# A change to a kernel

A Trainium2 kernel in Tile. Each change is traced through the code before it is run; then its result is given, and at the end why.

## The inputs

From the reference program:

~~~python
kernel_name = 'mk_adj_ffn_d2_adj_256_08e486'
~~~

The reference program's inputs, by name, type and shape:

~~~text
x: float32 [4096, 256]
adj: int32 [4096, 4096]
L0_gnn_W: float32 [4, 256, 64]
L0_gnn_a1: float32 [4, 64]
L0_gnn_a2: float32 [4, 64]
L0_ffn_ln_w: float32 [256]
L0_ffn_ln_b: float32 [256]
L0_ffn_W: float32 [256, 256]
L0_ffn_b: float32 [256]
L1_gnn_t: float32 []
L1_gnn_W1: float32 [4, 256, 64]
L1_gnn_a1: float32 [4, 128]
L1_gnn_W2: float32 [4, 256, 64]
L1_gnn_a2: float32 [4, 128]
L1_ffn_router_w1: float32 [256, 128]
L1_ffn_router_b1: float32 [128]
L1_ffn_router_w2: float32 [128, 6]
L1_ffn_router_b2: float32 [6]
L1_ffn_expert_w1: float32 [6, 256, 256]
L1_ffn_expert_b1: float32 [6, 256]
L1_ffn_expert_w2: float32 [6, 256, 256]
L1_ffn_expert_b2: float32 [6, 256]
L1_ffn_expert_w3: float32 [6, 256, 256]
L1_ffn_expert_b3: float32 [6, 256]
~~~

## The kernel

This version passes the check below. Parts that the changes do not touch are left out, as marked.

~~~python
import functools
import math
from contextlib import ExitStack
import concourse.bass as bass
import concourse.tile as tile
from concourse import mybir
from concourse.masks import make_identity
from concourse._compat import with_exitstack
F32 = mybir.dt.float32
BF16 = mybir.dt.bfloat16
F16 = mybir.dt.float16
I32 = mybir.dt.int32
AF = mybir.ActivationFunctionType
OP = mybir.AluOpType
AX = mybir.AxisListType
PSUM = bass.MemoryType.PSUM
DRAM = bass.MemoryType.DRAM
P = 128
C = 256
KC = C // P
H = 4
D = C // H
E = 6
G = 4
EPS = 1e-5
LEAK = 0.2
FFN_STEPS = 30
DV = D + 1
BIG = 2.0**60
SCALE = 2.0**-4
LOW = 2.0**11
TINY = 1e-30
def bcast_rows(ap, n=P):
    return bass.AP(tensor=ap.tensor, offset=ap.offset, ap=[[0, n]] + [list(x) for x in ap.ap])
@with_exitstack
def gnn_ffn_kernel(ctx: ExitStack, tc: tile.TileContext, a: dict, out: bass.AP):
    nc = tc.nc
    x, adj = a["x"], a["adj"]
    N = x.shape[0]
    NT = N // P
    NG = NT // G
    GR = G * P
    NJ = NT // 2
    const = ctx.enter_context(tc.tile_pool(name="const", bufs=1))
    keep = ctx.enter_context(tc.tile_pool(name="keep", bufs=1))
    stream = ctx.enter_context(tc.tile_pool(name="stream", bufs=4))
    dram = ctx.enter_context(tc.tile_pool(name="dram", bufs=1, space=DRAM))
    ident = const.tile([P, P], F32, name="ident")
    make_identity(nc, ident)
    ident16 = const.tile([P, P], BF16, name="ident16")
    nc.gpsimd.tensor_copy(ident16, ident)
    mone = const.tile([P, 1], F32, name="mone")
    nc.gpsimd.memset(mone, -1.0)
    ones = const.tile([2 * H, P], F32, name="ones")
    nc.gpsimd.memset(ones, 1.0)
    lnscale = const.tile([P, 1], F32, name="lnscale")
    nc.gpsimd.memset(lnscale, math.log(SCALE * LOW))
    mhalf = const.tile([P, G], F32, name="mhalf")
    nc.gpsimd.memset(mhalf, -0.5)
    edges = dram.tile([NT, P, N], BF16, name="edges")
    fd = dram.tile([2 * H, N], F32, name="fd")
    x1d = dram.tile([N, C], F32, name="x1d")
    x2d = dram.tile([N, C], F32, name="x2d")
    h1d = dram.tile([N, C], F32, name="h1d")
    x3d = dram.tile([N, C], F32, name="x3d")
    def rows_of(t, g):
        return t[g * GR : (g + 1) * GR, :].rearrange("(r p) c -> p r c", p=P)
    ahead = {}
    def rows_in():
        return stream.tile([P, G * C], F32, name="rows")
    def load_ahead(src, g, view=rows_of):
        t = rows_in().rearrange("p (r c) -> p r c", c=C)
        nc.sync.dma_start(t, view(src, g))
        ahead[g] = t
    def over_std(pool, src):
        st = pool.tile([P, G, 6], F32, name="ln_st")
        mv = pool.tile([P, G, 2], F32, name="ln_mv")
        for r in range(G):
            nc.vector.bn_stats(st[:, r, :], src[:, r, :])
        for r in range(G):
            nc.vector.bn_aggr(mv[:, r, :], st[:, r, :])
        rstd = pool.tile([P, G], F32, name="ln_rstd")
        nc.vector.tensor_scalar(rstd, mv[:, :, 1], EPS, None, op0=OP.add)
        nc.gpsimd.tensor_tensor(rstd, rstd, mhalf, OP.pow)
        return rstd, mv
    def transposed(psum, src, name="tp"):
        ps = psum.tile([P, KC, GR], F32, name=name)
        for k in range(KC):
            for r in range(G):
                nc.tensor.transpose(ps[:, k, r * P : (r + 1) * P], src[:, r, k * P : (k + 1) * P], ident)
        return ps
    def turned(q):
        return q % 8 in (1, 4, 6)
    sign = const.tile([P, NT], F32, name="sign")
    nc.gpsimd.memset(sign, 1.0)
    for q in range(NJ):
        if turned(q):
            nc.gpsimd.memset(sign[:, 2 * q : 2 * q + 2], -1.0)
    mean = const.tile([P, P], F32, name="mean")
    nc.gpsimd.memset(mean, 1.0 / C)
    def weights(tag, W, a_src, a_dst, norm):
        w = keep.tile([P, KC, C + 2 * H], F32, name=f"{tag}_w")
        def load(pool):
            for k in range(KC):
                nc.scalar.dma_start(
                    w[:, k, :C].rearrange("p (h o) -> p h o", h=H),
                    W[:, k * P : (k + 1) * P, :].rearrange("h p o -> p h o"),
                )
            ab = pool.tile([P, 2, H, D], F32, name=f"{tag}_ab")
            nc.scalar.dma_start(ab[:, 0], bcast_rows(a_src))
            nc.scalar.dma_start(ab[:, 1], bcast_rows(a_dst))
            return ab
        def make(pool, small_ps, ab):
            prod = pool.tile([P, 2, H, D], F32, name="prod")
            for k in range(KC):
                wk = w[:, k, :C].rearrange("p (h o) -> p h o", h=H)
                for s in range(2):
                    nc.vector.tensor_tensor(prod[:, s], wk, ab[:, s], OP.mult)
                nc.vector.tensor_reduce(
                    w[:, k, C:].rearrange("p (s h) -> p s h", s=2), prod, axis=AX.X, op=OP.add
                )
            if norm:
                pt = small_ps()[:, : C + 2 * H]
                for k in range(KC):
                    nc.tensor.matmul(pt, mean, w[:, k, :], start=(k == 0), stop=(k == KC - 1))
                for k in range(KC):
                    nc.vector.tensor_tensor(w[:, k, :], w[:, k, :], pt, OP.subtract)
        return w, (load, make)
    def attention(tag, src, norm, w, others, chunks, first, finish, following):
        starts = [sum(chunks[:c]) for c in range(len(chunks))]
        CM = max(chunks)
        with ExitStack() as scope:
            lay = scope.enter_context(tc.tile_pool(name=f"{tag}_lay", bufs=1))
            vals = lay.tile([P, NT, H, 2, 2, DV], F16, name="vals")
            r = lay.tile([P, NT, H], F32, name="r")
            f2b = lay.tile([P, NT, H], F32, name="f2b")
            hs = lay.tile([P, 1, H, DV], F32, name="hs")
            mask = scope.enter_context(tc.tile_pool(name=f"{tag}_mask", bufs=4))
            fpool = scope.enter_context(tc.tile_pool(name=f"{tag}_f", bufs=2))
            end = None if first else scope.enter_context(tc.tile_pool(name=f"{tag}_end", bufs=1))
            masks, arow, f1b = {}, {}, {}
            def load_f1(c, h):
                n0, w = starts[c] * P, chunks[c] * P
                f1b[c, h] = fpool.tile([P, CM * P], F32, name="f1b")
                nc.sync.dma_start(f1b[c, h][:, :w], bcast_rows(fd[h, n0 : n0 + w]))
            def load_mask(c, g):
                n0, w = starts[c] * P, chunks[c] * P
                m = masks[c, g] = mask.tile([P, 8, CM * P], BF16, name="m")
                nc.sync.dma_start(
                    m[:, :, :w], edges[g * 8 : (g + 1) * 8, :, n0 : n0 + w].rearrange("j p n -> p j n")
                )
            def load_rows(c, j):
                nt = chunks[c]
                arow[c, j] = rows_in().bitcast(BF16).rearrange("p (t n) -> p t n", n=2 * P)
                nc.gpsimd.dma_start(
                    arow[c, j][:, :nt, :],
                    adj[starts[c] * P : (starts[c] + nt) * P, j * P : (j + 2) * P].rearrange("(t p) n -> p t n", p=P),
                )
            def turn(pool, c, j):
                nt = chunks[c]
                tp = pool.tile([P, 8 * P], BF16, name="tp_m")
                for t in range(nt):
                    nc.tensor.transpose(
                        tp[:, t * P : (t + 1) * P], arow[c, j - j % 2][:, t, (j % 2) * P : (j % 2 + 1) * P], ident16
                    )
                return tp
            def to_mask(dst, tp, c, j):
                w = chunks[c] * P
                if turned(j // 2):
                    nc.vector.tensor_scalar(dst[:, :w], tp[:, :w], 0.0, -1.0, op0=OP.is_le, op1=OP.add)
                else:
                    nc.vector.tensor_scalar(dst[:, :w], tp[:, :w], 0.0, None, op0=OP.is_gt)
            def first_masks(pool, j):
                g = j // 8
                if j % 8 == 0:
                    masks[0, g] = mask.tile([P, 8, CM * P], BF16, name="m")
                for jj in (j, j + 1):
                    to_mask(masks[0, g][:, jj % 8, :], turn(pool, 0, jj), 0, jj)
                if j % 8 == 6:
                    w = chunks[0] * P
                    nc.sync.dma_start(
                        edges[g * 8 : (g + 1) * 8, :, :w].rearrange("j p n -> p j n"), masks[0, g][:, :, :w]
                    )
            with ExitStack() as ps:
                prep = ps.enter_context(tc.tile_pool(name=f"{tag}_prep", bufs=1))
                work = ps.enter_context(tc.tile_pool(name=f"{tag}_pw", bufs=2))
                ps_t = ps.enter_context(tc.tile_pool(name=f"{tag}_ppt", bufs=1, space=PSUM))
                ps_s = ps.enter_context(tc.tile_pool(name=f"{tag}_pps", bufs=1, space=PSUM))
                ps_h = ps.enter_context(tc.tile_pool(name=f"{tag}_pph", bufs=1, space=PSUM))
                ps_m = ps.enter_context(tc.tile_pool(name=f"{tag}_ppm", bufs=1, space=PSUM))
                xs = prep.tile([P, KC, NG], F32, name="xs")
                fs = prep.tile([P, NT, 2 * H], F32, name="fs")
                mb = prep.tile([P, 1, H], F32, name="mb")
                rows, xTs, halves, stds = {}, {}, {}, {}
                def small_ps():
                    return ps_s.tile([P, 512], F32, name="sp")
                def load(g):
                    if g in ahead:
                        rows[g] = ahead.pop(g)
                    elif first:
                        rows[g] = work.tile([P, G, C], F32, name="t", bufs=3)
                        nc.sync.dma_start(rows[g], rows_of(src, g))
                    else:
                        load_ahead(src, g)
                        rows[g] = ahead.pop(g)
                def columns(g):
                    n = rows[g]
                    if norm:
                        stds[g] = over_std(work, n)[0]
                    pt = transposed(ps_t, n)
                    xT = xTs[g] = work.tile([P, KC, GR], F32, name="xT")
                    if norm:
                        nc.scalar.copy(xT, pt)
                    else:
                        for k in range(KC):
                            nc.scalar.activation(
                                xT[:, k, :], pt[:, k, :], AF.Identity, accum_out=xs[:, k, g : g + 1]
                            )
                def greatest():
                    fm = prep.tile([P, 2 * H], F32, name="fm")
                    nc.vector.tensor_reduce(fm, fs[:, :G, :].rearrange("p t s -> p s t"), axis=AX.X, op=OP.max)
                    pt = small_ps()
                    nc.tensor.transpose(pt[: 2 * H, :P], fm, ident)
                    fx = prep.tile([2 * H, 1], F32, name="fx")
                    nc.vector.tensor_reduce(fx, pt[: 2 * H, :P], axis=AX.X, op=OP.max)
                    dm = prep.tile([2 * H, 2 * H], F32, name="dm")
                    nc.vector.tensor_scalar(dm, ident[: 2 * H, : 2 * H], fx, None, op0=OP.mult)
                    pt = small_ps()
                    nc.tensor.matmul(pt[:, : 2 * H], ones, dm, start=True, stop=True)
                    nc.vector.tensor_copy(mb[:, 0, :], pt[:, H : 2 * H])
                def products(g):
                    xT = xTs.pop(g)
                    phs = []
                    for i in range(G):
                        if i % 2 == 0:
                            phs.append(ps_h.tile([P, 2, 512], F32, name=f"ph{i // 2}"))
                        for k in range(KC):
                            nc.tensor.matmul(
                                phs[-1][:, i % 2, : C + 2 * H],
                                xT[:, k, i * P : (i + 1) * P],
# ... lines 241 to 245 left out
                    for i, ph in enumerate(phs):
                        t = g * G + 2 * i
                        f = ph[:, :, C : C + 2 * H]
                        if norm:
# ... lines 250 to 252 left out
                            )
                        else:
                            nc.vector.tensor_copy(fs[:, t : t + 2, :], f)
                    if g == 0:
                        greatest()
                    gm = work.tile([P, G, H], F32, name="gm")
                    nc.vector.tensor_tensor(gm, fs[:, at, H:], mb.to_broadcast([P, G, H]), OP.subtract)
                    bd = work.tile([P, 2, G, H], F32, name="bd")
# ... lines 261 to 265 left out
                    nc.tensor.transpose(
                        pt[: G * 2 * H, :P], fs[:, at, :].rearrange("p t s -> p (t s)"), ident
                    )
                    n = rows.pop(g)
                    if norm:
                        for k in range(KC):
                            for i in range(G):
                                nc.tensor.matmul(
                                    pt[:, P + k : P + k + 1],
                                    n[:, i, k * P : (k + 1) * P],
# ... lines 276 to 280 left out
                    rt = work.tile([G * 2 * H, P], F32, name="rt")
                    nc.scalar.copy(rt, pt[: G * 2 * H, :P])
                    nc.sync.dma_start(
                        fd[:, g * GR : (g + 1) * GR].rearrange("s (t p) -> t s p", p=P), rt
                    )
                    if (g + 1) * G == -(-chunks[0] // G) * G:
                        load_f1(0, 0)
                    b = bd
                    if norm:
                        b = work.tile([P, 2, G, H], F32, name="b")
                        nc.gpsimd.tensor_tensor(
                            b, bd, stds.pop(g)[:, None, :, None].to_broadcast([P, 2, G, H]), OP.mult
                        )
                    return phs, bd, b
                def upper(g, phs, bd, b):
                    at = slice(g * G, (g + 1) * G)
                    vs = []
                    for part in range(2):
                        v = halves[g, part] = work.tile([P, G, H, DV], F32, name="v", bufs=4)
                        nc.gpsimd.tensor_copy(v[:, :, :, D : D + 1], bd[:, part, :, :, None])
                        vs.append(v)
                    for i, ph in enumerate(phs):
                        for part in range(2):
                            nc.vector.tensor_tensor(
                                vs[part][:, 2 * i : 2 * i + 2, :, :D],
                                ph[:, :, :C].rearrange("p i (h o) -> p i h o", h=H),
                                b[:, part, 2 * i : 2 * i + 2, :, None].to_broadcast([P, 2, H, D]),
                                OP.mult,
                            )
                    for part in range(2):
                        nc.scalar.activation(vals[:, at, :, part, 0, :], vs[part], AF.Copy, scale=1.0 / LOW)
                def lower(g):
                    at = slice(g * G, (g + 1) * G)
                    for part in range(2):
                        nc.vector.scalar_tensor_tensor(
                            vals[:, at, :, part, 1, :].rearrange("p t h c -> p (t h) c"),
                            vals[:, at, :, part, 0, :].rearrange("p t h c -> p (t h) c"),
                            -LOW,
                            halves.pop((g, part)).rearrange("p t h c -> p (t h) c"),
                            op0=OP.mult,
                            op1=OP.add,
                        )
                if first:
                    for j in range(0, 6, 2):
                        load_rows(0, j)
                load(0)
                load(1)
                if not first:
                    load_mask(0, 0)
                made_masks = 0
                late = [functools.partial(make, prep, small_ps, get(prep)) for get, make in others]
                if late:
                    late.pop(0)()
                for g in range(NG + 2):
                    if g + 2 < NG:
# ... lines 336 to 346 left out
                    if first:
                        for _ in range(2 if g in (1, 2, 3, 4, 5, 6) else 1):
                            if made_masks < NT:
                                first_masks(ps_m, made_masks)
                                if made_masks + 6 < NT:
                                    load_rows(0, made_masks + 6)
                                made_masks += 2
                    elif g in (2, 4, 6):
                        load_mask(0, g // 2)
                    if g in (3, 5) and late:
                        late.pop(0)()
                if first:
                    assert made_masks == NT
                nc.vector.tensor_tensor(r, fs[:, :, :H], mb.to_broadcast([P, NT, H]), OP.add)
                nc.scalar.activation(r, r, AF.Exp, scale=1.0 - LEAK)
                xt = prep.tile([P, KC], F32, name="xt")
                nc.vector.tensor_reduce(xt, xs, axis=AX.X, op=OP.add)
                xsb = prep.tile([P, KC, P], F32, name="xsb")
                nc.gpsimd.tensor_copy(xsb, xt[:, :, None].to_broadcast([P, KC, P]))
                pt = small_ps()
                for k in range(KC):
                    nc.tensor.matmul(pt[:, :C], xsb[:, k, :], w[:, k, :C], start=(k == 0), stop=(k == KC - 1))
                nc.scalar.activation(
                    hs[:, 0, :, :D], pt[:, :C].rearrange("p (h o) -> p h o", h=H), AF.Copy, scale=TINY
                )
                nc.gpsimd.memset(hs[:, 0, :, D : D + 1], TINY * N)
            if first:
                end = scope.enter_context(tc.tile_pool(name=f"{tag}_end", bufs=1))
                made = scope.enter_context(tc.tile_pool(name=f"{tag}_made", bufs=2))
            work = scope.enter_context(tc.tile_pool(name=f"{tag}_work", bufs=2))
            ps_o = scope.enter_context(tc.tile_pool(name=f"{tag}_pso", bufs=1, space=PSUM))
            ps_m = scope.enter_context(tc.tile_pool(name=f"{tag}_psm", bufs=1, space=PSUM)) if first else None
            units = [(c, h, q) for c in range(len(chunks)) for h in range(H) for q in range(NJ)]
            steps, accs = {}, {}
            def step_of(c, h, q):
                w = chunks[c] * P
                st = steps[c, h, q] = work.tile([P, 2, CM * P], BF16, name="st", bufs=3)
                for s in range(2):
                    nc.scalar.activation(
                        st[:, s, :w], f1b[c, h][:, :w], AF.Relu, bias=f2b[:, 2 * q + s, h : h + 1], scale=BIG
                    )
            def sums(c, h):
                u = end.tile([P, CM, 2, DV], F32, name="u")
                for i0, n, acc in accs.pop((c, h)):
                    both = acc[:, :n, : 4 * DV].rearrange("p i (b s c) -> p i b s c", b=2, s=2)
                    lo = end.tile([P, 4, 2, DV], F32, name="lo", bufs=2)
                    nc.scalar.activation(lo[:, :n], both[:, :, :, 1, :], AF.Copy, scale=1.0 / LOW)
                    nc.vector.tensor_tensor(u[:, i0 : i0 + n], both[:, :, :, 0, :], lo[:, :n], OP.add)
                return u
            def close(c, h, u):
                nt, t0 = chunks[c], starts[c]
                v = u[:, :, 0, :]
                nc.vector.tensor_tensor(
                    v[:, :nt], v[:, :nt], r[:, t0 : t0 + nt, h : h + 1].to_broadcast([P, nt, DV]), OP.mult
                )
                nc.vector.tensor_tensor(v[:, :nt], v[:, :nt], u[:, :nt, 1, :], OP.add)
                yield
                nc.vector.tensor_tensor(v[:, :nt], v[:, :nt], hs[:, :, h, :].to_broadcast([P, nt, DV]), OP.add)
                z = end.tile([P, CM, 1], F32, name="z", bufs=2)
                nc.vector.reciprocal(z[:, :nt], v[:, :nt, D : D + 1])
                o = v[:, :, :D]
                nc.vector.tensor_tensor(o[:, :nt], v[:, :nt, :D], z[:, :nt].to_broadcast([P, nt, D]), OP.mult)
                e = end.tile([P, CM, D], F32, name="e")
                nc.scalar.activation(e[:, :nt], o[:, :nt], AF.Exp)
                yield
                finish(t0, nt, h, o[:, :nt], e[:, :nt], end)
            todo = []
            def make(c):
                n0, w = starts[c] * P, chunks[c] * P
                load_rows(c, 0)
                load_rows(c, 2)
                for j in range(NT):
                    if j % 2 == 0:
                        st = made.tile([P, 2, CM * P], BF16, name="ms")
                        if j + 4 < NT:
                            load_rows(c, j + 4)
                    tp = turn(ps_m, c, j)
                    yield
                    to_mask(st[:, j % 2, :], tp, c, j)
                    if j % 2 == 1:
                        nc.sync.dma_start(
                            edges[j - 1 : j + 1, :, n0 : n0 + w].rearrange("j p n -> p j n"), st[:, :, :w]
                        )
                    if j < NT - 4:
                        yield
            step_of(*units[0])
            closing, making = None, None
            for at, (c, h, q) in enumerate(units):
                nt, w = chunks[c], chunks[c] * P
                if q == 0 and h == 0 and first and c + 1 < len(chunks):
                    making = make(c + 1)
                if q == 4 and at + NJ < len(units):
                    load_f1(*units[at + NJ - 4][:2])
                if at + 1 < len(units):
                    step_of(*units[at + 1])
                m = masks[c, q // 4][:, 2 * (q % 4) : 2 * (q % 4) + 2, :w]
                st = steps.pop((c, h, q))
                m1 = work.tile([P, 2, CM * P], BF16, name="m1", bufs=3)
                nc.vector.tensor_tensor(
                    m1[:, :, :w], st[:, :, :w], m, OP.logical_and if turned(q) else OP.min
                )
                if not turned(q):
                    m2 = work.tile([P, 2, CM * P], BF16, name="m2")
                    nc.vector.tensor_tensor(m2[:, :, :w], m, m1[:, :, :w], OP.subtract)
                if making is not None:
                    next(making, None)
                if q == 0:
                    if at:
                        pc, ph_ = units[at - 1][:2]
                        closing = close(pc, ph_, sums(pc, ph_))
                    half = [4, nt - 4] if nt > 6 else [nt // 2, nt - nt // 2]
                    accs[c, h] = [
                        (0, half[0], ps_o.tile([P, 4, 512], F32, name="acc0")),
                        (half[0], half[1], ps_o.tile([P, CM - 4, 512], F32, name="acc1")),
                    ]
                elif q in (2, 4, 6) and closing is not None:
                    next(closing, None)
                for k in range(2):
                    for s in range(2):
# ... lines 466 to 468 left out
                        for i in range(n):
                            rows = slice((i0 + i) * P, (i0 + i + 1) * P)
                            if turned(q):
                                ops = [(m1, slice(0, 4 * DV)), (m, slice(2 * DV, 4 * DV))]
                            else:
                                ops = [(m1, slice(0, 2 * DV)), (m2, slice(2 * DV, 4 * DV))]
                            for n_, (lhs, cols) in enumerate(ops):
                                nc.tensor.matmul(
                                    acc[:, i, cols],
                                    lhs[:, s, rows],
                                    v[:, cols],
                                    start=(j == 0 and n_ == 0),
                                    stop=(j == NT - 1 and n_ == 1),
                                    skip_group_check=True,
                                )
                if h == H - 1 and q % 4 == 3 and c + 1 < len(chunks):
                    load_mask(c + 1, q // 4)
                if at == len(units) - 8:
                    for g in range(3):
                        load_ahead(*following[:1], g, *following[1:])
# ... lines 489 to 491 left out
    def to_rows(dst, src=None):
        def finish(t, n, h, u, e, work):
            def block(x):
                return x[t * P : (t + n) * P, h * D : (h + 1) * D].rearrange("(r p) d -> p r d", p=P)
            if src is None:
                nc.vector.tensor_scalar(u, u, 0.0, -1.0, op0=OP.max, op1=OP.add)
            else:
                old = work.tile([P, 8, D], F32, name="old")
                nc.sync.dma_start(old[:, :n], block(src))
                nc.vector.scalar_tensor_tensor(u, u, 0.0, old[:, :n], op0=OP.max, op1=OP.add)
            nc.vector.scalar_tensor_tensor(e, e, 1.0, u, op0=OP.min, op1=OP.add)
            nc.sync.dma_start(block(dst), e)
        return finish
    w0, make = weights("g0", a["L0_gnn_W"], a["L0_gnn_a1"], a["L0_gnn_a2"], True)
    gw, makers = [], []
    for n in range(2):
        av = a[f"L1_gnn_a{n + 1}"]
        for got, to in zip(weights(f"g{n + 1}", a[f"L1_gnn_W{n + 1}"], av[:, :D], av[:, D:], not n), (gw, makers)):
            to.append(got)
    attention("g0", x, True, w0, [make, *makers], [4, 7, 7, 7, 7], True, to_rows(x1d, x), [x1d])
    with ExitStack() as scope:
        one = scope.enter_context(tc.tile_pool(name="f_one", bufs=1))
        wT = one.tile([P, KC, C], F32, name="wT")
        bias = one.tile([P, C], F32, name="bias")
        last = one.tile([P, C], F32, name="last")
        y = one.tile([P, NT, C], F32, name="y")
        work = scope.enter_context(tc.tile_pool(name="f_work", bufs=3))
        small = scope.enter_context(tc.tile_pool(name="f_small", bufs=6))
        x1 = {}
        def load(g):
            if g not in ahead:
                load_ahead(x1d, g)
            x1[g] = ahead.pop(g)
        def init(g):
            t = x1.pop(g)
            rstd, mv = over_std(small, t)
            rs = small.tile([P, G], F32, name="rs")
            nc.vector.tensor_scalar(rs, rstd, 100.0, None, op0=OP.mult)
            nm = small.tile([P, G], F32, name="nm")
            nc.vector.scalar_tensor_tensor(nm, mv[:, :, 0], -1.0, rs, op0=OP.mult, op1=OP.mult)
            for r in range(G):
                nc.scalar.activation(
                    y[:, g * G + r, :], t[:, r, :], AF.Identity, scale=rs[:, r : r + 1], bias=nm[:, r : r + 1]
                )
        load(0)
        load(1)
        with tc.tile_pool(name="f_prep", bufs=1) as prep, tc.tile_pool(name="f_pps", bufs=1, space=PSUM) as pps:
            ln = prep.tile([2 * KC, P], F32, name="ln")
            nc.scalar.dma_start(ln[:KC], a["L0_ffn_ln_w"].rearrange("(k p) -> k p", p=P))
            nc.scalar.dma_start(ln[KC:], a["L0_ffn_ln_b"].rearrange("(k p) -> k p", p=P))
            wr = prep.tile([P, KC, C], F32, name="wr")
# ... lines 543 to 545 left out
            ps = pps.tile([P, 2 * KC], F32, name="ps_ln")
            nc.tensor.transpose(ps, ln, ident[: 2 * KC, : 2 * KC])
            lnT = prep.tile([P, 2 * KC], F32, name="lnT")
            nc.vector.tensor_scalar(lnT, ps, 100.0, None, op0=OP.mult)
            lbb = prep.tile([P, KC, P], F32, name="lbb")
            nc.vector.tensor_copy(lbb, lnT[:, KC:, None].to_broadcast([P, KC, P]))
            ps = pps.tile([P, KC, C], F32, name="ps_w")
            for k in range(KC):
                for o in range(KC):
                    nc.tensor.transpose(ps[:, k, o * P : (o + 1) * P], wr[:, o, k * P : (k + 1) * P], ident)
            raw = prep.tile([P, KC, C], F32, name="raw")
            nc.vector.tensor_copy(raw, ps)
            ps = pps.tile([P, C], F32, name="ps_b")
            for k in range(KC):
                nc.tensor.matmul(ps, lbb[:, k, :], raw[:, k, :], start=(k == 0), stop=(k == KC - 1))
            nc.vector.scalar_tensor_tensor(bias, bias, 100.0, ps, op0=OP.mult, op1=OP.add)
            nc.vector.tensor_scalar(last, bias, -100.0, None, op0=OP.add)
            for k in range(KC):
                nc.vector.tensor_scalar(raw[:, k, :], raw[:, k, :], lnT[:, k : k + 1], None, op0=OP.mult)
            ps = pps.tile([P, C], F32, name="ps_m")
            for k in range(KC):
                nc.tensor.matmul(ps, mean, raw[:, k, :], start=(k == 0), stop=(k == KC - 1))
            for k in range(KC):
                nc.vector.tensor_tensor(wT[:, k, :], raw[:, k, :], ps, OP.subtract)
        ps_t = scope.enter_context(tc.tile_pool(name="f_pst", bufs=2, space=PSUM))
        ps_o = scope.enter_context(tc.tile_pool(name="f_pso", bufs=2, space=PSUM))
        th, zs, rs, zT = {}, {}, {}, {}
        units = FFN_STEPS * NG
        for at in range(units + 4):
# ... lines 575 to 581 left out
            if at < units:
                g = at % NG
                th[at] = work.tile([P, G, C], F32, name="th")
# ... lines 585 to 588 left out
            if 0 <= at - 1 < units:
                z = zs[at - 1] = work.tile([P, G, C], F32, name="z", bufs=4)
                nc.scalar.activation(z, th.pop(at - 1), AF.Silu, scale=0.01)
                rs[at - 1] = over_std(small, z)[0]
            if 0 <= at - 3 < units:
# ... lines 594 to 596 left out
                po = ps_o.tile([P, G, C], F32, name="po")
# ... lines 598 to 623 left out
            if 0 <= at - 2 < units:
                zT[at - 2] = work.tile([P, KC, GR], F32, name="zT")
                nc.scalar.copy(zT[at - 2], pt)
    RH = a["L1_ffn_router_w1"].shape[1]
# ... lines 628 to 633 left out
    NB = 1 + 2 * KC * E
# ... lines 635 to 642 left out
    def runs_of(t, g):
        return t[g * GR : (g + 1) * GR, :].rearrange("(p r) c -> p r c", r=G)
# ... lines 645 to 656 left out
    with ExitStack() as scope:
        TR = 2 * P
        T = 2 * N // TR + E - 1
        T2 = 2 * T
        one = scope.enter_context(tc.tile_pool(name="m_one", bufs=1))
        bT = one.tile([P, NB], F32, name="bT")
        acc = one.tile([P, NT, C], F32, name="acc")
        ws = one.tile([P, 2, NT], F32, name="ws")
        bsel = one.tile([P, T, 2 * KC], F32, name="bsel")
        expert = one.tile([P, T], I32, name="expert")
        dest = one.tile([P, T2], I32, name="dest")
        source = one.tile([P, T2], I32, name="source")
        ew = [one.tile([P, E, KC, C], F32, name=f"ew{i}") for i in range(3)]
        b3 = one.tile([P, E, C], F32, name="b3")
        nd = dram.tile([N, C], F32, name="nd")
        yd = dram.tile([2 * N + T * TR, C], F32, name="yd")
        with ExitStack() as rs:
            work = rs.enter_context(tc.tile_pool(name="r_work", bufs=2))
            rone = rs.enter_context(tc.tile_pool(name="r_one", bufs=1))
            psum = rs.enter_context(tc.tile_pool(name="r_ps", bufs=1, space=PSUM))
            ps_t = rs.enter_context(tc.tile_pool(name="r_pst", bufs=2, space=PSUM))
            def bank(name):
                return psum.tile([P, 512], F32, name=name)
# ... lines 680 to 682 left out
            lg = rone.tile([P, NT, E], F32, name="lg")
            rows, stds, fTs, rhs = {}, {}, {}, {}
            for g in range(NG + 2):
# ... lines 686 to 690 left out
                if 2 <= g:
# ... lines 692 to 695 left out
                    rh = rhs[g - 2] = work.tile([RH, GR], F32, name="rh")
                    nc.scalar.activation(rh, ps[:RH], AF.Relu, bias=bT[:RH, 0:1])
                if 1 <= g <= NG:
# ... lines 699 to 701 left out
                    nmr = work.tile([P, G], F32, name="nmr")
                    nc.vector.scalar_tensor_tensor(nmr, mv[:, :, 0], -1.0, rstd, op0=OP.mult, op1=OP.mult)
                    n = work.tile([P, G, C], F32, name="n")
# ... lines 705 to 709 left out
                    fT = fTs[u] = work.tile([P, KC, GR], F32, name="fT")
# ... lines 711 to 731 left out
            def numbers(name, pattern, base, step, dtype=F32):
                shape = [P] + [n for _, n in pattern]
                ti = rone.tile(shape, I32, name=f"{name}_i")
                nc.gpsimd.iota(ti, pattern=[list(x) for x in pattern], base=base, channel_multiplier=step)
                tf = rone.tile(shape, dtype, name=name)
                nc.gpsimd.tensor_copy(tf, ti)
                return tf
            HB = NT // 2
# ... lines 740 to 742 left out
            code = rone.tile([P, 2, NT, 2], F16, name="code")
# ... lines 744 to 748 left out
            before = rone.tile([P, P], F32, name="before")
# ... lines 750 to 753 left out
            before16 = rone.tile([P, P], BF16, name="before16")
            nc.gpsimd.tensor_copy(before16, before)
            all16 = rone.tile([P, P], BF16, name="all16")
            nc.gpsimd.memset(all16, 1.0)
            def over(t, n=NT, m=E):
                return t[:, :, None].to_broadcast([P, n, m])
            def best(src, name):
                t = rone.tile([P, NT], F32, name=name)
                nc.vector.tensor_reduce(t, src, axis=AX.X, op=OP.max)
                return t
            nc.vector.tensor_tensor(lg, lg, over(best(lg, "lmax")), OP.subtract)
            nc.scalar.activation(lg, lg, AF.Exp)
            tot = rone.tile([P, NT], F32, name="tot")
# ... lines 767 to 769 left out
            order = rone.tile([P, NT, E], F32, name="order")
            for e in range(E):
                nc.gpsimd.memset(order[:, :, e : e + 1], float(E - e))
            hot = rone.tile([P, 2, NT, E], F32, name="hot")
# ... lines 774 to 782 left out
            any_ = rone.tile([P, E, NT], BF16, name="any")
            nc.vector.tensor_tensor(any_.rearrange("p e t -> p t e"), hot[:, 0], hot[:, 1], OP.add)
            upto = rone.tile([P, E, NT], BF16, name="upto")
            below = rone.tile([P, E, NT], BF16, name="below")
# ... lines 787 to 794 left out
            ends = rone.tile([P, 2, E], F32, name="ends")
            nc.vector.tensor_copy(ends, psb[:, : 2 * E].rearrange("p (s e) -> p s e", s=2))
            count = rone.tile([P, E], F32, name="count")
            nc.vector.tensor_tensor(count, ends[:, 1], ends[:, 0], OP.subtract)
            many = rone.tile([P, E, N // TR], F32, name="many")
# ... lines 800 to 807 left out
            tiles = rone.tile([P, E], F32, name="tiles")
            nc.vector.tensor_reduce(tiles, many, axis=AX.X, op=OP.add)
            first = rone.tile([P, E], F32, name="first")
            nc.vector.tensor_tensor_scan(first, tiles, tiles, 0.0, OP.add, OP.max)
            nc.vector.tensor_tensor(first, first, tiles, OP.subtract)
            shift = rone.tile([P, E], F32, name="shift")
            nc.vector.scalar_tensor_tensor(shift, first, float(TR), ends[:, 0], op0=OP.mult, op1=OP.subtract)
            at_ = rone.tile([P, E, NT], F32, name="at_")
# ... lines 816 to 818 left out
            mine = rone.tile([P, 2, NT, E], F32, name="mine")
            for i in range(2):
                nc.vector.tensor_tensor(mine[:, i], hot[:, i], at_.rearrange("p e t -> p t e"), OP.mult)
            pos = rone.tile([P, 2, NT], F32, name="pos")
            nc.vector.tensor_reduce(pos, mine, axis=AX.X, op=OP.add)
            posi = rone.tile([P, 2, NT], I32, name="posi")
            nc.vector.tensor_copy(posi, pos)
            nc.vector.tensor_scalar(posi, posi, 7, None, op0=OP.arith_shift_right)
            hi = rone.tile([P, 2, NT], F16, name="hi")
            nc.vector.tensor_copy(hi, posi)
            lo = rone.tile([P, 2, NT], F16, name="lo")
            nc.vector.scalar_tensor_tensor(lo, hi, -float(P), pos, op0=OP.mult, op1=OP.add)
            psi = bank("ps_r")
            for b in range(2 * NT // HB):
                i, t0 = b // 2, b % 2 * HB
                here = slice(t0, t0 + HB)
                ohl = work.tile([P, P, HB], F16, name="ohl")
# ... lines 836 to 838 left out
                ohh = work.tile([P, T2, HB], F32, name="ohh")
# ... lines 840 to 852 left out
            lst = rone.tile([P, T2, 2], F32, name="lst")
            nc.vector.tensor_copy(lst, psi[:, : 2 * T2].rearrange("p (n w) -> p n w", w=2))
            none = rone.tile([P, T2], F32, name="none")
            nc.vector.scalar_tensor_tensor(none, lst[:, :, 1], 0.0, place, op0=OP.is_equal, op1=OP.mult)
            df = rone.tile([P, T2], F32, name="df")
            nc.vector.scalar_tensor_tensor(df, lst[:, :, 1], float(GR), lst[:, :, 0], op0=OP.mult, op1=OP.add)
            nc.vector.scalar_tensor_tensor(df, df, -float(GR), none, op0=OP.add, op1=OP.add)
            sf = rone.tile([P, T2], F32, name="sf")
# ... lines 861 to 864 left out
            seen = rone.tile([P, T, E - 1], F32, name="seen")
# ... lines 866 to 871 left out
            ex = rone.tile([P, T], F32, name="ex")
            nc.vector.tensor_reduce(ex, seen, axis=AX.X, op=OP.add)
            nc.vector.tensor_copy(expert, ex)
            ohe = rone.tile([P, T, E], F32, name="ohe")
# ... lines 876 to 878 left out
            sel = rone.tile([P, T, 2 * KC, E], F32, name="sel")
# ... lines 880 to 892 left out
        work = scope.enter_context(tc.tile_pool(name="m_work", bufs=3))
        ps_t = scope.enter_context(tc.tile_pool(name="m_pst", bufs=2, space=PSUM))
        ps_h = scope.enter_context(tc.tile_pool(name="m_psh", bufs=2, space=PSUM))
        ps_o = scope.enter_context(tc.tile_pool(name="m_pso", bufs=2, space=PSUM))
        rows, xT, hT, which, held = {}, {}, {}, {}, {}
        scatters = []
        def gather(i):
            rows[i] = work.tile([P, 2, C], F32, name="gx", bufs=4)
            for r in range(2):
                nc.gpsimd.indirect_dma_start(
                    out=rows[i][:, r, :],
                    out_offset=None,
                    in_=nd[:, :],
                    in_offset=bass.IndirectOffsetOnAxis(ap=source[:, 2 * i + r : 2 * i + r + 1], axis=0),
                )
        def turn(i):
            src = rows.pop(i)
            pt = ps_t.tile([P, KC, TR], F32, name="pt")
            for k in range(KC):
                for r in range(2):
                    nc.tensor.transpose(pt[:, k, r * P : (r + 1) * P], src[:, r, k * P : (k + 1) * P], ident)
            xT[i] = work.tile([P, KC, TR], F32, name="xT")
            nc.vector.tensor_copy(xT[i], pt)
        def fetch(i):
            which[i] = nc.values_load(
                expert[0:1, i : i + 1],
                engines=[mybir.EngineType.PE, mybir.EngineType.DVE, mybir.EngineType.Activation],
                min_val=0,
                max_val=E - 1,
                skip_runtime_bounds_check_because="a count of E - 1 comparisons",
            )
            held[i] = []
            for layer, copy in enumerate((nc.vector.tensor_copy, nc.scalar.copy)):
                held[i].append(work.tile([P, KC, C], F32, name=f"w{layer}"))
                copy(held[i][layer], ew[layer][:, bass.DynSlice(which[i], 1)].rearrange("p o k c -> p (o k) c"))
        def hidden(i, layer, src):
            ph = ps_h.tile([P, KC, TR], F32, name=f"ph{layer}")
# ... lines 930 to 939 left out
            hT[i] = work.tile([P, KC, TR], F32, name=f"h{layer}")
# ... lines 941 to 946 left out
        def result(i):
            src = hT.pop(i)
            po = ps_o.tile([P, 2, C], F32, name="po")
# ... lines 950 to 959 left out
            y = work.tile([P, 2, C], F32, name="ye")
# ... lines 961 to 994 left out
        def back(g, i):
            y = work.tile([P, G, C], F32, name="y", bufs=8)
            nc.sync.dma_start(y, runs_of(yd, i * NG + g))
            return y
# ... lines 999 to 1010 left out
_INS = [
# ... lines 1012 to 1017 left out
def kernel(**inputs):
# ... lines 1019 to 1023 left out
    for name in _INS:
        v = _np.ascontiguousarray(inputs[name])
        arrays[f"in_{name}_dram"] = v
        args[name] = nc.dram_tensor(
            f"in_{name}_dram", v.shape, mybir.dt.from_np(v.dtype), kind="ExternalInput"
        ).ap()
    out = nc.dram_tensor("out_0_dram", arrays["in_x_dram"].shape, F32, kind="ExternalOutput").ap()
# ... lines 1031 to 1035 left out
~~~

## The check

Each version is built for the chip and then run in the instruction-level simulator with its race detector on. The run must end, and the outputs must be finite and agree with the reference within bounds. A version can fail by a data race, a semaphore race, a deadlock, NaN or inf, wrong values, a read of memory that it has not written, or a refusal by the build. The simulator fills memory that was never written with NaN and refuses most reads of bytes that still belong to an earlier tile. Tile gives a tile its slot at its first write; tiles of one tag take their slots in the order in which the code first writes them, while other ready work may be reordered; a deadlock over slots is found when the kernel is built.

## Change 1, to the kernel above

~~~diff
--- before.py
+++ after.py
@@ -47,8 +47,6 @@
     dram = ctx.enter_context(tc.tile_pool(name="dram", bufs=1, space=DRAM))
     ident = const.tile([P, P], F32, name="ident")
     make_identity(nc, ident)
-    ident16 = const.tile([P, P], BF16, name="ident16")
-    nc.gpsimd.tensor_copy(ident16, ident)
     mone = const.tile([P, 1], F32, name="mone")
     nc.gpsimd.memset(mone, -1.0)
     ones = const.tile([2 * H, P], F32, name="ones")
@@ -57,7 +55,7 @@
     nc.gpsimd.memset(lnscale, math.log(SCALE * LOW))
     mhalf = const.tile([P, G], F32, name="mhalf")
     nc.gpsimd.memset(mhalf, -0.5)
-    edges = dram.tile([NT, P, N], BF16, name="edges")
+    edges = dram.tile([N, N], BF16, name="edges")
     fd = dram.tile([2 * H, N], F32, name="fd")
     x1d = dram.tile([N, C], F32, name="x1d")
     x2d = dram.tile([N, C], F32, name="x2d")
@@ -90,7 +88,7 @@
                 nc.tensor.transpose(ps[:, k, r * P : (r + 1) * P], src[:, r, k * P : (k + 1) * P], ident)
         return ps
     def turned(q):
-        return q % 8 in (1, 4, 6)
+        return q % 3 == 0
     sign = const.tile([P, NT], F32, name="sign")
     nc.gpsimd.memset(sign, 1.0)
     for q in range(NJ):
@@ -138,7 +136,7 @@
             mask = scope.enter_context(tc.tile_pool(name=f"{tag}_mask", bufs=4))
             fpool = scope.enter_context(tc.tile_pool(name=f"{tag}_f", bufs=2))
             end = None if first else scope.enter_context(tc.tile_pool(name=f"{tag}_end", bufs=1))
-            masks, arow, f1b = {}, {}, {}
+            masks, f1b = {}, {}
             def load_f1(c, h):
                 n0, w = starts[c] * P, chunks[c] * P
                 f1b[c, h] = fpool.tile([P, CM * P], F32, name="f1b")
@@ -146,48 +144,31 @@
             def load_mask(c, g):
                 n0, w = starts[c] * P, chunks[c] * P
                 m = masks[c, g] = mask.tile([P, 8, CM * P], BF16, name="m")
+                nc.sync.dma_start_transpose(m[:, :, :w], edges[n0 : n0 + w, g * 8 * P : (g + 1) * 8 * P])
+            def load_edges(dst, t, q):
+                nq = dst.shape[1]
+                nc.gpsimd.dma_start(
+                    dst, adj[t * P : (t + 1) * P, q * 2 * P : (q + nq) * 2 * P].rearrange("p (q n) -> p q n", n=2 * P)
+                )
+            def to_masks(rows, t, q):
+                nq = rows.shape[1]
+                a = -q % 3
+                b = a + (nq - a) // 3 * 3
+                plain = [rows[:, a:b].rearrange("p (i r) n -> p i r n", r=3)[:, :, 1:]]
+                plain += [x for x in (rows[:, :a], rows[:, b + 1 :]) if x.shape[1]]
+                for x in plain:
+                    nc.vector.tensor_scalar(x, x, 0.0, None, op0=OP.is_gt)
+                x = rows[:, a::3]
+                nc.vector.tensor_scalar(x, x, 0.0, -1.0, op0=OP.is_le, op1=OP.add)
                 nc.sync.dma_start(
-                    m[:, :, :w], edges[g * 8 : (g + 1) * 8, :, n0 : n0 + w].rearrange("j p n -> p j n")
-                )
-            def load_rows(c, j):
-                nt = chunks[c]
-                arow[c, j] = rows_in().bitcast(BF16).rearrange("p (t n) -> p t n", n=2 * P)
-                nc.gpsimd.dma_start(
-                    arow[c, j][:, :nt, :],
-                    adj[starts[c] * P : (starts[c] + nt) * P, j * P : (j + 2) * P].rearrange("(t p) n -> p t n", p=P),
-                )
-            def turn(pool, c, j):
-                nt = chunks[c]
-                tp = pool.tile([P, 8 * P], BF16, name="tp_m")
-                for t in range(nt):
-                    nc.tensor.transpose(
-                        tp[:, t * P : (t + 1) * P], arow[c, j - j % 2][:, t, (j % 2) * P : (j % 2 + 1) * P], ident16
-                    )
-                return tp
-            def to_mask(dst, tp, c, j):
-                w = chunks[c] * P
-                if turned(j // 2):
-                    nc.vector.tensor_scalar(dst[:, :w], tp[:, :w], 0.0, -1.0, op0=OP.is_le, op1=OP.add)
-                else:
-                    nc.vector.tensor_scalar(dst[:, :w], tp[:, :w], 0.0, None, op0=OP.is_gt)
-            def first_masks(pool, j):
-                g = j // 8
-                if j % 8 == 0:
-                    masks[0, g] = mask.tile([P, 8, CM * P], BF16, name="m")
-                for jj in (j, j + 1):
-                    to_mask(masks[0, g][:, jj % 8, :], turn(pool, 0, jj), 0, jj)
-                if j % 8 == 6:
-                    w = chunks[0] * P
-                    nc.sync.dma_start(
-                        edges[g * 8 : (g + 1) * 8, :, :w].rearrange("j p n -> p j n"), masks[0, g][:, :, :w]
-                    )
+                    edges[t * P : (t + 1) * P, q * 2 * P : (q + nq) * 2 * P].rearrange("p (q n) -> p q n", n=2 * P), rows
+                )
             with ExitStack() as ps:
                 prep = ps.enter_context(tc.tile_pool(name=f"{tag}_prep", bufs=1))
                 work = ps.enter_context(tc.tile_pool(name=f"{tag}_pw", bufs=2))
                 ps_t = ps.enter_context(tc.tile_pool(name=f"{tag}_ppt", bufs=1, space=PSUM))
                 ps_s = ps.enter_context(tc.tile_pool(name=f"{tag}_pps", bufs=1, space=PSUM))
                 ps_h = ps.enter_context(tc.tile_pool(name=f"{tag}_pph", bufs=1, space=PSUM))
-                ps_m = ps.enter_context(tc.tile_pool(name=f"{tag}_ppm", bufs=1, space=PSUM))
                 xs = prep.tile([P, KC, NG], F32, name="xs")
                 fs = prep.tile([P, NT, 2 * H], F32, name="fs")
                 mb = prep.tile([P, 1, H], F32, name="mb")
@@ -197,9 +178,6 @@
                 def load(g):
                     if g in ahead:
                         rows[g] = ahead.pop(g)
-                    elif first:
-                        rows[g] = work.tile([P, G, C], F32, name="t", bufs=3)
-                        nc.sync.dma_start(rows[g], rows_of(src, g))
                     else:
                         load_ahead(src, g)
                         rows[g] = ahead.pop(g)
@@ -320,14 +298,18 @@
                             op0=OP.mult,
                             op1=OP.add,
                         )
-                if first:
-                    for j in range(0, 6, 2):
-                        load_rows(0, j)
                 load(0)
                 load(1)
-                if not first:
+                if first:
+                    staged = []
+                    for t in range(chunks[0]):
+                        if t % 2 == 0:
+                            m = mask.tile([P, 8, CM * P], BF16, name="m")
+                            m = m.rearrange("p j n -> p (j n)")[:, : 2 * N].rearrange("p (t n) -> p t n", t=2)
+                        staged.append(m[:, t % 2].rearrange("p (q n) -> p q n", n=2 * P))
+                        load_edges(staged[t], t, 0)
+                else:
                     load_mask(0, 0)
-                made_masks = 0
                 late = [functools.partial(make, prep, small_ps, get(prep)) for get, make in others]
                 if late:
                     late.pop(0)()
@@ -345,18 +327,15 @@
                     if 1 <= g <= NG:
                         upper(g - 1, *now)
                     if first:
-                        for _ in range(2 if g in (1, 2, 3, 4, 5, 6) else 1):
-                            if made_masks < NT:
-                                first_masks(ps_m, made_masks)
-                                if made_masks + 6 < NT:
-                                    load_rows(0, made_masks + 6)
-                                made_masks += 2
+                        if 2 <= g < 2 + chunks[0]:
+                            to_masks(staged[g - 2], g - 2, 0)
+                        if g == 2 + chunks[0]:
+                            for i in range(4):
+                                load_mask(0, i)
                     elif g in (2, 4, 6):
                         load_mask(0, g // 2)
                     if g in (3, 5) and late:
                         late.pop(0)()
-                if first:
-                    assert made_masks == NT
                 nc.vector.tensor_tensor(r, fs[:, :, :H], mb.to_broadcast([P, NT, H]), OP.add)
                 nc.scalar.activation(r, r, AF.Exp, scale=1.0 - LEAK)
                 xt = prep.tile([P, KC], F32, name="xt")
@@ -372,10 +351,8 @@
                 nc.gpsimd.memset(hs[:, 0, :, D : D + 1], TINY * N)
             if first:
                 end = scope.enter_context(tc.tile_pool(name=f"{tag}_end", bufs=1))
-                made = scope.enter_context(tc.tile_pool(name=f"{tag}_made", bufs=2))
             work = scope.enter_context(tc.tile_pool(name=f"{tag}_work", bufs=2))
             ps_o = scope.enter_context(tc.tile_pool(name=f"{tag}_pso", bufs=1, space=PSUM))
-            ps_m = scope.enter_context(tc.tile_pool(name=f"{tag}_psm", bufs=1, space=PSUM)) if first else None
             units = [(c, h, q) for c in range(len(chunks)) for h in range(H) for q in range(NJ)]
             steps, accs = {}, {}
             def step_of(c, h, q):
@@ -412,23 +389,17 @@
                 finish(t0, nt, h, o[:, :nt], e[:, :nt], end)
             todo = []
             def make(c):
-                n0, w = starts[c] * P, chunks[c] * P
-                load_rows(c, 0)
-                load_rows(c, 2)
-                for j in range(NT):
-                    if j % 2 == 0:
-                        st = made.tile([P, 2, CM * P], BF16, name="ms")
-                        if j + 4 < NT:
-                            load_rows(c, j + 4)
-                    tp = turn(ps_m, c, j)
-                    yield
-                    to_mask(st[:, j % 2, :], tp, c, j)
-                    if j % 2 == 1:
-                        nc.sync.dma_start(
-                            edges[j - 1 : j + 1, :, n0 : n0 + w].rearrange("j p n -> p j n"), st[:, :, :w]
-                        )
-                    if j < NT - 4:
-                        yield
+                halves = [(starts[c] + t, q) for t in range(chunks[c]) for q in (0, NJ // 2)]
+                got = {}
+                for i in range(-2, len(halves)):
+                    if i + 2 < len(halves):
+                        t = rows_in().bitcast(BF16).rearrange("p (q n) -> p q n", n=2 * P)
+                        got[i + 2] = t
+                        load_edges(t, *halves[i + 2])
+                    if i >= 0:
+                        for _ in range(3):
+                            yield
+                        to_masks(got.pop(i), *halves[i])
             step_of(*units[0])
             closing, making = None, None
             for at, (c, h, q) in enumerate(units):
@@ -508,7 +479,7 @@
         av = a[f"L1_gnn_a{n + 1}"]
         for got, to in zip(weights(f"g{n + 1}", a[f"L1_gnn_W{n + 1}"], av[:, :D], av[:, D:], not n), (gw, makers)):
             to.append(got)
-    attention("g0", x, True, w0, [make, *makers], [4, 7, 7, 7, 7], True, to_rows(x1d, x), [x1d])
+    attention("g0", x, True, w0, [make, *makers], [4, 4, 8, 8, 8], True, to_rows(x1d, x), [x1d])
     with ExitStack() as scope:
         one = scope.enter_context(tc.tile_pool(name="f_one", bufs=1))
         wT = one.tile([P, KC, C], F32, name="wT")
~~~

### Trace

1. Hunks in order.
- `ident16` is removed.
- `edges` becomes `[N, N]` BF16, rows by columns.
- `turned(q)` becomes `q % 3 == 0`; it feeds `sign` and the unit loop.
- `arow` is removed.
- `load_mask` becomes `dma_start_transpose` into tag `m`. New `load_edges` is a GpSimd casting DMA. New `to_masks` works in place and stores to `edges`. `load_rows`, `turn`, `to_mask` and `first_masks` go.
- The prep `ps_m` pool goes.
- `load` always uses `load_ahead` (tag `rows`, 4 slots).
- The first layer stages chunk 0 in two `m` tiles.
- The prep loop calls `to_masks` and four `load_mask(0, i)`.
- `made` and the second `ps_m` go.
- `make(c)` is rewritten over half rows.
- The g0 chunks become `[4, 4, 8, 8, 8]`, so CM goes from 7 to 8.

2. Sizes. The chunks sum to 32, so NT = 32, N = 4096, NG = 8, NJ = 16. An `m` tile is 8 × 1024 BF16 = 8192 elements = 2N, so the staging view fits exactly: two rows of 16 blocks of 256. A `rows` tile is 4096 bytes = 2048 BF16 = 8 blocks, which equals `NJ // 2`.

3. Does `to_masks` agree with `turned`?
- q = 0, nq = 16: a = 0, b = 15. Plain blocks are 1, 2, 4, 5, …, 13, 14; `rows[:, :0]` and `rows[:, 16:]` are meant to be dropped by `if x.shape[1]`. `rows[:, 0::3]` gives 0, 3, …, 15, all multiples of 3.
- q = 0, nq = 8: b = 6. Plain 1, 2, 4, 5 and 7; turned 0, 3, 6.
- q = 8, nq = 8: `-q % 3` = 1, b = 1 + 6 = 7. Plain 2, 3, 5, 6 and 0; turned 1, 4, 7, which are global 9, 12, 15.

Every block is converted once and the sets match `q % 3 == 0`. The empty slices are formed before they are filtered; the Trainium skill does not say whether the builder accepts them.

4. q = 0 is now turned; before it was not. The first matmul at j = 0 has `start=True` over columns 0 to 4·DV = 260. The second writes 130 to 260 without start, where the bits were just set, so it adds. Each `acc[:, i]` is its own 512-column bank. The sum is m1·v on the low half and (m1 + m)·v on the high half, the same form as any other turned q. The last q = 15 is turned too, and `stop` still falls on `n_ == 1`.

5. Mask layout. `m[p, j, n]` must be `edges[n0 + n, (g*8 + j)*P + p]`, the same meaning as the old PE transposes. Source is `[w, 1024]`, destination `[128, 8, w]`, BF16, into SBUF, issued from `nc.sync`. The Trainium skill, "DMA: Bandwidth & Descriptors", asks for HWDGE, a 2-byte dtype and an SBUF destination, and warns about two transposing queues. All of these transposes are on one queue. The cast in `load_edges` sits on GpSimd, where casts belong.

6. Slots of tag `m` in prep. Staging takes two of four slots. `to_masks` runs at g = 2 to 5 and stores them. At g = 6 four loads follow: two take free slots and two take the staged slots after their stores. `edges` rows 0 to 511 are all stored by then, so the transposes read written bytes.

7. Tag `rows` in prep: the loop loads group g + 2 while earlier groups are popped in `products`; lines 336 to 346 are left out. With the staging off this tag, four slots serve only x rows.

8. PSUM in the main loop with CM = 8: `acc0` 4 banks and `acc1` `CM - 4` = 4 banks, 8 in all, with `ps_m` gone. For nt = 8, `half` = [4, 4]; for nt = 4, [2, 2]. `old` holds 8 rows, enough.

9. Does `make` finish within a chunk? A chunk has H × NJ = 64 units, one `next` each. For an 8-tile chunk there are 16 halves and 48 yields. Half i is converted at call 3i + 4, so the last one at call 49 (unit 48, h = 3, q = 0). The first `load_mask(c + 1, 0)` is at h = 3, q = 3, unit 51. All stores are traced before it. For chunk 1, 8 halves end at call 25. At most three `rows` tiles are live: i, i + 1, i + 2, out of four.

10. `load_mask(c + 1, q // 4)` takes the slot of `masks[c, q // 4]`, whose last readers at h = 3 are traced just before it. The `load_ahead` at `len(units) - 8` falls in the last chunk, where nothing is being made.

11. SBUF in prep, per partition.
- `lay`: `vals` 32·4·2·2·65·2 = 66560; `r` and `f2b` 1024; `hs` 1056 padded. Total 68640.
- `mask` 65536; `fpool` 8192; `stream` 16384.
- `keep`: three weights of 2112 = 6336, more if lines left out add any.
- `const`: about 1.8 KiB.

These come to about 166900.
- Prep `work`: `v` 4 × 4160 = 16640, `xT` 8192, `rt` 1024, small tiles about 1200; about 27000.
- `prep`: three `ab` 6144, `prod` 2048, `fs` 1024, `xsb` 1024, small tiles about 250; about 10500.

The total is about 204400, under about 208 KiB. Against the passing version, growth of 8192 + 1024 is outweighed by the removed `t` tag (12288).

12. SBUF in the main loop. The base is 166900.
- `work`: `st` 3 × 4096, `m1` 3 × 4096, `m2` 2 × 4096 = 32768.
- `end`: `u` 4160, `lo` 2 × 2080, `z` 64, `e` 2048, `old` 2048 = 12480.

The total is about 212150, within 1 KiB of the 208 KiB that the Trainium skill, "SBUF — State Buffer", gives as usable. In bytes, `const` is 512 + 32 + 512 + 32 + 32 + 128 + 512 = 1760, so the base is 1760 + 6336 + 16384 + 68640 + 65536 + 8192 = 166848. The sum is 212096, a margin of about 700 bytes. Compared with the old version: growth 8192 + 1024 + 4096 + 512 + 256 = 14080, savings 7168 (`made`) + 256, net about +6660. SBUF tiles of `keep` or `const` in left-out lines that add up to more than about 700 bytes would spend the margin. The chunks of the later layers are not printed; `old` at 8 rows and their lack of `ps_m` allow CM = 8 there, with `end`, `work` and prep pools of the same kind.

13. Later layers read `edges` through the same `load_mask`, after all 4096 rows are stored. Their `turned` and `sign` come from the same function.

14. Weighing. The printed lines show no certain fault: mask indices, slot order, yields and banks all close. Possible faults are build refusals: the SBUF margin of about 700 bytes, the 2-D to 3-D transposing DMA, the empty slices. The riskiest new access is the transposing read of `edges` for chunk c + 1; `for _ in range(3): yield` closes it, since the last store is traced at unit 48, before the load at unit 51. The forecast is a pass, with a refusal by the build as the main alternative.

Verdict before the run: it passes the check (chance of passing: 62 in 100).

### Result

The version passed the check. It also gave the right result on a Trainium2 chip.

## Why change 1 passed

A near version produced NaN or inf:

~~~text
NonfiniteError: edges_79 has 262144 nan elements, 25%
~~~

From that version to this one:

~~~diff
--- before.py
+++ after.py
@@ -398,5 +398,5 @@
                         load_edges(t, *halves[i + 2])
                     if i >= 0:
-                        for _ in range(4):
+                        for _ in range(3):
                             yield
                         to_masks(got.pop(i), *halves[i])
~~~

The tightest place is the pacing of `make(c)` against `load_mask(c + 1, q // 4)`. The rule comes from the code: a transposing load of `edges` sees only the stores written before it in program order, and `make` advances by one `next(making, None)` per unit.

The first load stands at h = 3, q = 3, which is unit 51, after call 52. An 8-tile chunk has 16 halves. With `for _ in range(3): yield`, half i is stored at call 3i + 4, so the last is stored at call 49, before that load.

With `range(4)`, half i is stored at call 4i + 5, so only halves 0 to 11 (tiles 0 to 5) precede the load. The 4-tile chunk 1 still finishes, at call 33. For chunk 2, the load reads 1024 × 1024 = 1048576 elements, and the rows of tiles 6 and 7 are unwritten: 256 × 1024 = 262144, or 25%. That is the count in the message. The message names only `edges_79`, so the reader is likely `load_mask(2, 0)`.

On a chip those rows would hold stale DRAM bytes rather than NaN (not run).

The trace in hindsight. Step 9 decided it: the last store falls at call 49 (unit 48) and the first load at unit 51, and step 14 named that line. The result settles three doubts that step 14 left open: the build accepts the empty slices, the transposing DMA from a 2-D source into `m[:, :, :w]`, and the SBUF total, recounted as 212096 bytes with a margin of about 700. The chip run confirms the mask layout of step 5. Steps 4 and 7 rested partly on left-out lines. Steps 12 and 13 rested on unprinted later layers, and CM = 8 there was a guess.

To carry over. When a generator spreads stores to a DRAM tile over loop trips, count the `next` call at which each store is written, using the largest chunk. Compare that with the trip that first loads those rows, not with the end of the loop.
